# A change to a kernel

A Trainium2 kernel in Tile for eight cores. Each change is traced through the code before it is run; then its result is given, and at the end why.

## The inputs

From the reference program:

~~~python
kernel_name = 'mk_adj_preln_d4_adj_r2_9ab509'
~~~

The reference program's inputs, by name, type and shape, before any split over the cores:

~~~text
x: bfloat16 [128, 128, 256]
adj: bfloat16 [128, 128, 128]
L0_gnn_W1: bfloat16 [512, 256]
L0_gnn_b1: bfloat16 [512]
L0_gnn_gamma: bfloat16 [512]
L0_gnn_beta: bfloat16 [512]
L0_gnn_W2: bfloat16 [256, 512]
L0_gnn_b2: bfloat16 [256]
L1_gnn_W: bfloat16 [256, 256]
L1_gnn_b: bfloat16 [256]
L2_gnn_w: bfloat16 [256, 256]
L2_gnn_a: bfloat16 [256]
L3_gnn_W1: bfloat16 [256, 256]
L3_gnn_b1: bfloat16 [256]
L3_gnn_W2: bfloat16 [256, 256]
L3_gnn_b2: bfloat16 [256]
L3_gnn_W3: bfloat16 [256, 256]
L3_gnn_b3: bfloat16 [256]
~~~

## The kernel

This version passes the check below.

~~~python
from concourse import mybir
import concourse.bass as bass
A = mybir.AluOpType
F = mybir.ActivationFunctionType
BF = mybir.dt.bfloat16
FP = mybir.dt.float32
G = 4
NB = 4
EPS = 1e-5
LAG = 4
def input_shard_spec():
    return {
        "x": (("core_a", "core_b", "hbm"), None, None),
        "adj": (("core_a", "core_b", "hbm"), None, None),
    }
class K:
    def __init__(self, tc, ins, outs, cp, sb, ps):
        self.tc, self.ins, self.outs = tc, ins, outs
        self.nc = tc.nc
        self.cp, self.sb, self.ps = cp, sb, ps
        self.last = {}
        self.n = 0
        self.cur = 3
    RING = {"xn", "xb", "xh", "x1", "x2", "x3", "xc", "th", "z", "tt", "uu", "o", "l0h", "l1h", "l2h", "l3h",
            "l1t", "l2t", "l0aT", "l1aT", "l2aT", "l3aT", "XT", "XU", "s2_", "s3_"}
    def st(self, shape, dt, name, pool=None):
        if pool is not None:
            return pool.tile(shape, dt, name=name)
        base, b = name[:-1], name[-1]
        if base in self.RING:
            return self.sb.tile(shape, dt, name=name, tag=f"ring{b}", bufs=8)
        return self.sb.tile(shape, dt, name=name, tag=name)
    def pt(self, shape=(128, 512), dt=FP):
        self.n += 1
        t = self.ps.tile(list(shape), dt, name=f"p{self.n}", tag=f"bank{self.cur}")
        return t
    def mm(self, tile, out, lhsT, rhs, start=True, stop=True):
        i = self.nc.tensor.matmul(out, lhsT, rhs, start=start, stop=stop)
        self.chain(tile, i)
    def tr(self, tile, out, in_):
        i = self.nc.tensor.transpose(out, in_, self.ident[:])
        self.chain(tile, i)
    def chain(self, tile, i):
        prev = self.last.get(id(tile))
        if prev is not None:
            self.tc.add_manual_dep(
                i.ins, prev.ins.name,
                mybir.DependencyInfo(mybir.DependencyClass.NoSync, mybir.DependencyReason.DATA),
                reason="bank order")
        self.last[id(tile)] = i
        self.keep = getattr(self, "keep", [])
        self.keep.append(tile)
    def load_batch(self, b):
        nc = self.nc
        adjn = self.st([128, G, 128], BF, f"adjn{b}")
        nc.sync.dma_start(out=adjn[:], in_=self.ins["adj"][b * G:(b + 1) * G].rearrange("g c e -> c g e"))
        xn = self.st([128, G, 256], BF, f"xn{b}")
        nc.sync.dma_start(out=xn[:], in_=self.ins["x"][b * G:(b + 1) * G].rearrange("g c d -> c g d"))
        return adjn, xn
    def early(self):
        nc, cp = self.nc, self.cp
        v, g = nc.vector, nc.gpsimd
        st = lambda s, d, n: self.st(s, d, n, cp)
        identf = self.identf = st([128, 128], FP, "identf")
        g.memset(identf[:], 1.0)
        g.affine_select(out=identf[:], in_=identf[:], pattern=[[1, 128]], compare_op=A.is_equal, fill=0.0, base=0, channel_multiplier=-1)
        self.ident = st([128, 128], BF, "ident")
        v.tensor_copy(self.ident[:], identf[:])
        self.ident4 = st([128, G, 128], BF, "ident4")
        for i in range(G):
            v.tensor_copy(self.ident4[:, i, :], self.ident[:])
        self.ones = st([128, 128], BF, "ones")
        v.memset(self.ones[:], 1.0)
        self.mhalf = st([128, G], FP, "mhalf")
        g.memset(self.mhalf[:], -0.5)
    def load_consts(self):
        nc, cp, ins = self.nc, self.cp, self.ins
        st = lambda s, d, n: self.st(s, d, n, cp)
        q = nc.scalar
        self.w1n = st([128, 4, 256], BF, "w1n")
        q.dma_start(out=self.w1n[:], in_=ins["L0_gnn_W1"][:, :].rearrange("(k p) d -> p k d", p=128))
        self.rows = st([16, 128], BF, "rows")
        for nm, lo, n in (("L0_gnn_b1", 0, 4), ("L0_gnn_gamma", 4, 4), ("L0_gnn_beta", 8, 4), ("L3_gnn_b1", 12, 2), ("L3_gnn_b2", 14, 2)):
            q.dma_start(out=self.rows[lo:lo + n, :], in_=ins[nm][:].rearrange("(k p) -> k p", p=128))
        self.w2n = st([128, 2, 512], BF, "w2n")
        q.dma_start(out=self.w2n[:], in_=ins["L0_gnn_W2"][:, :].rearrange("(k p) d -> p k d", p=128))
        def bload(nm):
            t = st([128, 256], BF, nm + "b")
            q.dma_start(out=t[:], in_=ins[nm][:].partition_broadcast(128))
            return t
        self.b2b = bload("L0_gnn_b2")
        def wload(nm):
            t = st([128, 2, 256], BF, nm)
            q.dma_start(out=t[:], in_=ins[nm][:, :].rearrange("(k p) d -> p k d", p=128))
            return t
        self.W_1 = wload("L1_gnn_W")
        self.b4 = st([4, 256], BF, "b4")
        q.dma_start(out=self.b4[:], in_=ins["L1_gnn_b"][:].partition_broadcast(4))
        self.w_2 = wload("L2_gnn_w")
        self.ab = bload("L2_gnn_a")
        self.W3 = [wload(f"L3_gnn_W{i}") for i in (1, 2, 3)]
        self.b3b = bload("L3_gnn_b3")
    def consts(self):
        nc, cp, ins = self.nc, self.cp, self.ins
        v, a, g = nc.vector, nc.scalar, nc.gpsimd
        st = lambda s, d, n: self.st(s, d, n, cp)
        w1n, w2n, rows, b4, ab = self.w1n, self.w2n, self.rows, self.b4, self.ab
        identf = self.identf
        self.sel8 = st([8, G, 128], BF, "sel8")
        s2 = st([8, G], FP, "sel2")
        v.tensor_tensor(s2[:], identf[0:8, 0:4], identf[0:8, 4:8], A.add)
        for i in range(G):
            v.tensor_scalar(self.sel8[:, i, :], self.ones[0:8, :], s2[:, i:i + 1], None, A.mult)
        self.bsel = st([4, G, 256], BF, "bsel")
        for i in range(G):
            v.tensor_scalar(self.bsel[:, i, :], b4[:], identf[0:4, i:i + 1], None, A.mult)
        pr = self.pt([128, 16], BF)
        i = nc.tensor.transpose(pr[:], rows[:], self.ident[0:16, 0:16])
        self.chain(pr, i)
        self.cols = st([128, 16], FP, "cols")
        v.tensor_copy(self.cols[:], pr[:])
        cols = self.cols
        self.W1T = st([128, 2, 512], BF, "W1T")
        for dc in range(2):
            p = self.pt([128, 512], BF)
            for hc in range(4):
                self.tr(p, p[:, hc * 128:(hc + 1) * 128], w1n[:, hc, dc * 128:(dc + 1) * 128])
            a.activation(self.W1T[:, dc, :], p[:], F.Copy)
        W2T = st([128, 4, 256], BF, "W2T")
        for hp in range(2):
            p = self.pt([128, 2, 256], BF)
            for k in range(2):
                for oc in range(2):
                    hc = hp * 2 + k
                    self.tr(p, p[:, k, oc * 128:(oc + 1) * 128], w2n[:, oc, hc * 128:(hc + 1) * 128])
            a.activation(W2T[:, hp * 2:hp * 2 + 2, :], p[:], F.Copy)
        gb = st([128, 4, 128], BF, "gb")
        bb = st([128, 4, 128], BF, "bb")
        for hc in range(4):
            v.tensor_scalar(gb[:, hc, :], self.ones[:], cols[:, 4 + hc:5 + hc], 1.0 / 512, A.mult, A.mult)
            v.tensor_scalar(bb[:, hc, :], self.ones[:], cols[:, 8 + hc:9 + hc], None, A.mult)
        p = self.pt([128, 2, 256])
        for hc in range(4):
            self.mm(p, p[:, 0, :], gb[:, hc, :], W2T[:, hc, :], start=hc == 0, stop=hc == 3)
        for hc in range(4):
            self.mm(p, p[:, 1, :], bb[:, hc, :], W2T[:, hc, :], start=hc == 0, stop=hc == 3)
        cm = st([128, 256], FP, "cm")
        v.tensor_copy(cm[:], p[:, 0, :])
        self.v0 = st([128, 256], FP, "v0")
        v.tensor_copy(self.v0[:], p[:, 1, :])
        self.W2c = st([128, 4, 256], BF, "W2c")
        for hc in range(4):
            v.scalar_tensor_tensor(self.W2c[:, hc, :], W2T[:, hc, :], cols[:, 4 + hc:5 + hc], cm[:], A.mult, A.subtract)
        wac = st([128, 2], FP, "wac")
        scr = st([128, 256], BF, "wascr")
        for k in range(2):
            v.tensor_tensor_reduce(scr[:], self.w_2[:, k, :], ab[:], op0=A.mult, op1=A.add, scale=1.0, scalar=0.0, accum_out=wac[:, k:k + 1])
        hi = st([128, 2], BF, "wahi")
        lo = st([128, 2], FP, "walo")
        hif = st([128, 2], FP, "wahif")
        v.tensor_copy(hi[:], wac[:])
        v.tensor_copy(hif[:], hi[:])
        v.tensor_tensor(lo[:], wac[:], hif[:], A.subtract)
        p = self.pt([128, 2, 128])
        for k in range(2):
            dh = st([128, 2, 128], BF, f"wad{k}")
            v.tensor_scalar(dh[:, 0, :], self.ident[:], hif[:, k:k + 1], None, A.mult)
            v.tensor_scalar(dh[:, 1, :], self.ident[:], lo[:, k:k + 1], None, A.mult)
            self.mm(p, p[:, k, :], self.ones[:], dh[:, 0, :], start=True, stop=False)
            self.mm(p, p[:, k, :], self.ones[:], dh[:, 1, :], start=False, stop=True)
        self.wab = st([128, 256], FP, "wab")
        v.tensor_copy(self.wab[:], p[:].rearrange("p a b -> p (a b)"))
    def ln(self, b, tag, x, extra=None, on_act=False):
        nc = self.nc
        v, a, g = nc.vector, nc.scalar, nc.gpsimd
        s6 = self.st([128, G, 6], FP, f"{tag}s6{b}")
        mv = self.st([128, G, 2], FP, f"{tag}mv{b}")
        for i in range(G):
            v.bn_stats(s6[:, i, :], x[:, i, :])
            v.bn_aggr(mv[:, i, :], s6[:, i, :])
        ve = self.st([128, G], FP, f"{tag}ve{b}")
        v.tensor_scalar(ve[:], mv[:, :, 1], EPS, None, A.add)
        rs = self.st([128, G], FP, f"{tag}rs{b}")
        g.tensor_tensor(rs[:], ve[:], self.mhalf[:], A.pow)
        if extra is not None:
            rs2 = self.st([128, G], FP, f"{tag}rx{b}")
            g.tensor_tensor(rs2[:], rs[:], extra[:], A.mult)
            rs = rs2
        nm = self.st([128, G], FP, f"{tag}nm{b}")
        v.scalar_tensor_tensor(nm[:], mv[:, :, 0], -1.0, rs[:], A.mult, A.mult)
        h = self.st([128, G, 256], BF, f"{tag}h{b}")
        if on_act:
            for i in range(G):
                a.activation(h[:, i, :], x[:, i, :], F.Relu, bias=nm[:, i:i + 1], scale=rs[:, i:i + 1])
        else:
            t = self.st([128, G, 256], BF, f"{tag}t{b}")
            for i in range(G):
                v.tensor_scalar(t[:, i, :], x[:, i, :], rs[:, i:i + 1], nm[:, i:i + 1], A.mult, A.add)
            v.tensor_scalar(h[:], t[:], 0.0, None, A.max)
        return h
    def left(self, b, tag, h, adjm):
        a = self.nc.scalar
        aT = self.st([128, 2, G * 128], BF, f"{tag}aT{b}")
        for dc in range(2):
            p = self.pt([128, G, 128])
            for i in range(G):
                self.mm(p, p[:, i, :], h[:, i, dc * 128:(dc + 1) * 128], adjm[:, i, :])
            a.activation(aT[:, dc, :], p[:].rearrange("p g n -> p (g n)"), F.Copy)
        return aT
    def batch(self, b, adjn, xn):
        nc = self.nc
        v, a, g = nc.vector, nc.scalar, nc.gpsimd
        st, pt, mm = self.st, self.pt, self.mm
        self.cur = b
        one = self.ones[:, 0:1]
        p = pt([128, G, 128], BF)
        for i in range(G):
            self.tr(p, p[:, i, :], adjn[:, i, :])
        adjT = st([128, G, 128], BF, f"adjT{b}")
        a.activation(adjT[:], p[:], F.Copy)
        H = st([128, G, 128], BF, f"H{b}")
        v.tensor_scalar(H[:], adjn[:], 0.0, None, A.not_equal)
        HT = st([128, G, 128], BF, f"HT{b}")
        v.tensor_scalar(HT[:], adjT[:], 0.0, None, A.not_equal)
        A1T = st([128, G, 128], BF, f"A1T{b}")
        v.tensor_tensor(A1T[:], HT[:], self.ident4[:], A.max)
        yield
        self.cur = b
        p = pt([128, 16])
        for i in range(G):
            mm(p, p[:, i:i + 1], H[:, i, :], one)
            mm(p, p[:, 4 + i:5 + i], HT[:, i, :], adjT[:, i, 0:1])
            mm(p, p[:, 8 + i:9 + i], A1T[:, i, :], one)
            mm(p, p[:, 12 + i:13 + i], adjT[:, i, :], one)
        sst = st([128, 16], FP, f"sst{b}")
        v.tensor_copy(sst[:], p[:])
        rc = st([128, 8], FP, f"rc{b}")
        v.tensor_scalar(rc[:], sst[:, 0:8], 2e-38, None, A.max)
        rr = st([128, 8], FP, f"rr{b}")
        v.reciprocal(rr[:], rc[:])
        Dn = st([128, G], FP, f"Dn{b}")
        v.scalar_tensor_tensor(Dn[:], sst[:, 4:8], 0.0, rr[:, 4:8], A.is_gt, A.mult)
        dinv = st([128, G], FP, f"dinv{b}")
        g.tensor_tensor(dinv[:], sst[:, 8:12], self.mhalf[:], A.pow)
        sd = st([128, G], BF, f"sd{b}")
        g.tensor_tensor(sd[:], sst[:, 8:12], dinv[:], A.mult)
        dd = st([128, G, 128], BF, f"dd{b}")
        for i in range(G):
            v.tensor_scalar(dd[:, i, :], self.ident[:], Dn[:, i:i + 1], None, A.mult)
        yield
        p = pt([128, G, 128])
        for i in range(G):
            mm(p, p[:, i, :], H[:, i, :], dd[:, i, :])
        HD = st([128, G, 128], BF, f"HD{b}")
        for i in range(G):
            a.activation(HD[:, i, :], p[:, i, :], F.Copy, scale=rr[:, i:i + 1])
        p = pt([128, G, 128])
        for i in range(G):
            mm(p, p[:, i, :], HT[:, i, :], HD[:, i, :])
        A2 = st([128, G, 128], BF, f"A2{b}")
        a.activation(A2[:], p[:], F.Copy)
        p = pt([4, 128])
        mm(p, p[:], sd[:], self.ident[:])
        sdT = st([4, 128], BF, f"sdT{b}")
        v.tensor_copy(sdT[:], p[:])
        yield
        h = self.ln(b, "l0", xn, on_act=True)
        yield
        xh = st([128, G, 256], BF, f"xh{b}")
        xb = st([128, G, 256], BF, f"xb{b}")
        for i in range(G):
            g.tensor_tensor(xb[:, i, :], xn[:, i, :], self.b2b[:], A.add)
        for i in range(G):
            g.tensor_tensor(xh[:, i, :], xb[:, i, :], h[:, i, :], A.add)
        yield
        aT = self.left(b, "l0", h, A2)
        rT = st([128, 4, 512], BF, f"rT{b}")
        sq = st([128, 4, 512], BF, f"sq{b}")
        for hc in range(4):
            if hc % 2 == 0:
                yield
            p = pt()
            for dc in range(2):
                mm(p, p[:], self.W1T[:, dc, hc * 128:(hc + 1) * 128], aT[:, dc, :], start=dc == 0, stop=dc == 1)
            a.activation(rT[:, hc, :], p[:], F.Relu, bias=self.cols[:, hc:hc + 1])
            if hc % 2:
                v.tensor_tensor(sq[:, hc, :], rT[:, hc, :], rT[:, hc, :], A.mult)
            else:
                g.tensor_tensor(sq[:, hc, :], rT[:, hc, :], rT[:, hc, :], A.mult)
        yield
        ps = pt([128, 8])
        for i in range(G):
            for hc in range(4):
                mm(ps, ps[:, i:i + 1], rT[:, hc, i * 128:(i + 1) * 128], one, start=hc == 0, stop=hc == 3)
        for i in range(G):
            for hc in range(4):
                mm(ps, ps[:, 4 + i:5 + i], sq[:, hc, i * 128:(i + 1) * 128], one, start=hc == 0, stop=hc == 3)
        ms = st([128, 8], FP, f"ms{b}")
        v.tensor_scalar(ms[:], ps[:], 1.0 / 512, None, A.mult)
        pz = []
        for j in range(2):
            p = pt([128, 2, 256])
            for k in range(2):
                i = 2 * j + k
                for hc in range(4):
                    mm(p, p[:, k, :], rT[:, hc, i * 128:(i + 1) * 128], self.W2c[:, hc, :], start=hc == 0, stop=hc == 3)
            pz.append(p)
        m2 = st([128, G], FP, f"m2{b}")
        v.tensor_tensor(m2[:], ms[:, 0:4], ms[:, 0:4], A.mult)
        va = st([128, G], FP, f"va{b}")
        v.tensor_tensor(va[:], ms[:, 4:8], m2[:], A.subtract)
        vb = st([128, G], FP, f"vb{b}")
        v.tensor_scalar(vb[:], va[:], 0.0, EPS, A.max, A.add)
        rs2 = st([128, G], FP, f"rs2{b}")
        g.tensor_tensor(rs2[:], vb[:], self.mhalf[:], A.pow)
        z = st([128, G, 256], BF, f"z{b}")
        for i in range(G):
            v.scalar_tensor_tensor(z[:, i, :], pz[i // 2][:, i % 2, :], rs2[:, i:i + 1], self.v0[:], A.mult, A.add)
        yield
        x1 = st([128, G, 256], BF, f"x1{b}")
        for j in range(2):
            p = pt([128, 2, 256])
            for k in range(2):
                mm(p, p[:, k, :], A2[:, 2 * j + k, :], z[:, 2 * j + k, :])
            v.tensor_tensor(x1[:, 2 * j:2 * j + 2, :], p[:], xh[:, 2 * j:2 * j + 2, :], A.add)
        yield
        h = self.ln(b, "l1", x1, extra=dinv)
        yield
        aT = self.left(b, "l1", h, A1T)
        yield
        th = st([128, G, 256], BF, f"th{b}")
        x2 = st([128, G, 256], BF, f"x2{b}")
        for j in range(2):
            p = pt([128, 2, 256])
            for k in range(2):
                i = 2 * j + k
                mm(p, p[:, k, :], sdT[:], self.bsel[:, i, :], start=True, stop=False)
                for dc in range(2):
                    mm(p, p[:, k, :], aT[:, dc, i * 128:(i + 1) * 128], self.W_1[:, dc, :], start=False, stop=dc == 1)
                a.activation(th[:, i, :], p[:, k, :], F.Tanh, scale=dinv[:, i:i + 1])
            v.tensor_tensor(x2[:, 2 * j:2 * j + 2, :], x1[:, 2 * j:2 * j + 2, :], th[:, 2 * j:2 * j + 2, :], A.add)
        yield
        h = self.ln(b, "l2", x2)
        yield
        s4 = st([128, G], FP, f"s4{b}")
        for i in range(G):
            scr = st([128, 256], BF, f"scr{b}")
            v.tensor_tensor_reduce(scr[:], h[:, i, :], self.wab[:], op0=A.mult, op1=A.add, scale=1.0, scalar=0.0, accum_out=s4[:, i:i + 1])
        s8 = st([128, 8], BF, f"s8{b}")
        v.tensor_copy(s8[:, 0:4], s4[:])
        v.tensor_tensor(s8[:, 4:8], s4[:], s8[:, 0:4], A.subtract)
        p = pt([8, 128])
        mm(p, p[:], s8[:], self.ident[:])
        sT = st([8, 128], BF, f"sT{b}")
        v.tensor_copy(sT[:], p[:])
        p = pt([128, G, 128])
        for i in range(G):
            mm(p, p[:, i, :], self.sel8[:, i, :], sT[:], start=True, stop=False)
            mm(p, p[:, i, :], sT[:], self.sel8[:, i, :], start=False, stop=True)
        yield
        tt = st([128, G, 128], FP, f"tt{b}")
        a.activation(tt[:], p[:], F.Tanh, scale=0.125)
        uu = st([128, G, 128], FP, f"uu{b}")
        v.scalar_tensor_tensor(uu[:], tt[:], 0.1, tt[:], A.mult, A.max)
        ee = st([128, G, 128], BF, f"ee{b}")
        a.activation(ee[:], uu[:], F.Exp, scale=8.0)
        AT = st([128, G, 128], BF, f"AT{b}")
        v.tensor_tensor(AT[:], ee[:], adjT[:], A.mult)
        yield
        p = pt([128, G])
        for i in range(G):
            mm(p, p[:, i:i + 1], AT[:, i, :], one)
        r1 = st([128, G], FP, f"r1{b}")
        v.reciprocal(r1[:], p[:])
        ra = st([128, G], FP, f"ra{b}")
        v.tensor_tensor(ra[:], r1[:], sst[:, 12:16], A.mult)
        aT = self.left(b, "l2", h, AT)
        yield
        x3 = st([128, G, 256], BF, f"x3{b}")
        for j in range(2):
            p = pt([128, 2, 256])
            for k in range(2):
                i = 2 * j + k
                for dc in range(2):
                    mm(p, p[:, k, :], aT[:, dc, i * 128:(i + 1) * 128], self.w_2[:, dc, :], start=dc == 0, stop=dc == 1)
                v.scalar_tensor_tensor(x3[:, i, :], p[:, k, :], ra[:, i:i + 1], x2[:, i, :], A.mult, A.add)
        yield
        h = self.ln(b, "l3", x3, on_act=True)
        xc = st([128, G, 256], BF, f"xc{b}")
        for i in range(G):
            g.tensor_tensor(xc[:, i, :], x3[:, i, :], self.b3b[:], A.add)
        yield
        aT = self.left(b, "l3", h, adjT)
        yield
        XT = st([128, 2, G * 128], BF, f"XT{b}")
        for hc in range(2):
            p = pt()
            for dc in range(2):
                mm(p, p[:], self.W3[0][:, dc, hc * 128:(hc + 1) * 128], aT[:, dc, :], start=dc == 0, stop=dc == 1)
            a.activation(XT[:, hc, :], p[:], F.Relu, bias=self.cols[:, 12 + hc:13 + hc])
        yield
        sup = self.support(b, "s2", XT, self.W3[1])
        yield
        XT = st([128, 2, G * 128], BF, f"XU{b}")
        for hc in range(2):
            p = pt([128, G, 128])
            for i in range(G):
                mm(p, p[:, i, :], sup[:, i, hc * 128:(hc + 1) * 128], adjT[:, i, :])
            a.activation(XT[:, hc, :], p[:].rearrange("p g n -> p (g n)"), F.Relu, bias=self.cols[:, 14 + hc:15 + hc])
        yield
        sup = self.support(b, "s3", XT, self.W3[2])
        yield
        o = st([128, G, 256], BF, f"o{b}")
        for j in range(2):
            p = pt([128, 2, 256])
            for k in range(2):
                mm(p, p[:, k, :], adjT[:, 2 * j + k, :], sup[:, 2 * j + k, :])
            v.tensor_tensor(o[:, 2 * j:2 * j + 2, :], p[:], xc[:, 2 * j:2 * j + 2, :], A.add)
        self.gather(b, o, self.io)
    def support(self, b, tag, XT, W):
        sup = self.st([128, G, 256], BF, f"{tag}_{b}")
        for j in range(2):
            p = self.pt([128, 2, 256])
            for k in range(2):
                i = 2 * j + k
                for hc in range(2):
                    self.mm(p, p[:, k, :], XT[:, hc, i * 128:(i + 1) * 128], W[:, hc, :], start=hc == 0, stop=hc == 1)
            self.nc.scalar.activation(sup[:, 2 * j:2 * j + 2, :], p[:], F.Copy)
        return sup
    def gather(self, b, o, ep):
        tc, nc = self.tc, self.nc
        every = ep.tile([128, 8, G * 256], BF, name=f"every{b}", tag="every", bufs=2)
        with tc.collective(replica_groups=[list(range(8))], shared_outs=[every[:]], sems=1) as cc:
            (recv,) = cc.sems
            inc = cc.remote_dma_broadcast_einops(every[:], o[:].rearrange("p g d -> p (g d)"), remote_sem=recv, repeat="R p f -> S p R f")
            cc.wait_inc(recv, inc, acquire=[every[:]])
        ov = self.outs[0][:, :, :].rearrange("(r q) c d -> c r q d", r=8)
        for r in range(8):
            nc.sync.dma_start(out=ov[:, r, b * G:(b + 1) * G, :], in_=every[:, r, :].rearrange("p (g d) -> p g d", g=G))
def kernel(tc, ins, outs):
    with (
        tc.sbuf_pool(name="cp", bufs=1) as cp,
        tc.sbuf_pool(name="io", bufs=1) as io,
        tc.sbuf_pool(name="sb", bufs=1) as sb,
        tc.tile_pool(name="ps", bufs=2, space=bass.MemoryType.PSUM) as ps,
    ):
        k = K(tc, ins, outs, cp, sb, ps)
        k.io = io
        k.early()
        loads = [k.load_batch(0)]
        k.load_consts()
        loads += [k.load_batch(b) for b in range(1, NB)]
        bt = [k.batch(b, *loads[b]) for b in range(NB)]
        order = sorted((step + LAG * b, b) for b in range(NB) for step in range(40))
        for n, (_, b) in enumerate(order):
            if n == 4:
                k.cur = 3
                k.consts()
            k.cur = b
            next(bt[b], None)
~~~

## The check

Each version is built for the chip and then run in the instruction-level simulator with its race detector on. The run must end, and the outputs must be finite and agree with the reference within bounds. A version can fail by a data race, a semaphore race, a deadlock, NaN or inf, wrong values, a read of memory that it has not written, or a refusal by the build. The simulator fills memory that was never written with NaN and refuses most reads of bytes that still belong to an earlier tile. Tile gives a tile its slot at its first write; tiles of one tag take their slots in the order in which the code first writes them, while other ready work may be reordered; a deadlock over slots is found when the kernel is built. The race detector takes semaphore waits and drains, with what follows from them, as order. Queue order serves between TensorE's matmuls and transposes, except in the row-tile case below; on another engine it does not order a compute instruction's write after an earlier compute instruction's read, whatever the distance. It also counts as data races, when nothing orders them, two engines on one PSUM bank and 32-partition quadrant, reads included; two matmuls from different row tiles of one tiling mode into one bank and quadrant; and two Pool instructions in which different Q7 cores both read or both write the same 16 partitions, the cores being counted from each operand's start partition. A wait on an engine's compute instruction covers its earlier compute instructions. Most reads of SBUF or PSUM bytes last written under another tensor's name are refused, padding included.

## Change 1, to the kernel above

~~~diff
--- before.py
+++ after.py
@@ -1,5 +1,6 @@
 from concourse import mybir
 import concourse.bass as bass
+from concourse.libnrt import PhysicalAddress, get_dma_mask_from_physical, logical_to_physical_core_id
 A = mybir.AluOpType
 F = mybir.ActivationFunctionType
 BF = mybir.dt.bfloat16
@@ -28,7 +29,9 @@
             return pool.tile(shape, dt, name=name)
         base, b = name[:-1], name[-1]
         if base in self.RING:
-            return self.sb.tile(shape, dt, name=name, tag=f"ring{b}", bufs=8)
+            return self.sb.tile(shape, dt, name=name, tag=f"ring{b}", bufs=7)
+        if base in ("sq", "H", "HT", "dd", "HD"):
+            return self.sb.tile(shape, dt, name=name, tag=base, bufs=2)
         return self.sb.tile(shape, dt, name=name, tag=name)
     def pt(self, shape=(128, 512), dt=FP):
         self.n += 1
@@ -427,16 +430,30 @@
                     self.mm(p, p[:, k, :], XT[:, hc, i * 128:(i + 1) * 128], W[:, hc, :], start=hc == 0, stop=hc == 1)
             self.nc.scalar.activation(sup[:, 2 * j:2 * j + 2, :], p[:], F.Copy)
         return sup
-    def gather(self, b, o, ep):
-        tc, nc = self.tc, self.nc
-        every = ep.tile([128, 8, G * 256], BF, name=f"every{b}", tag="every", bufs=2)
-        with tc.collective(replica_groups=[list(range(8))], shared_outs=[every[:]], sems=1) as cc:
-            (recv,) = cc.sems
-            inc = cc.remote_dma_broadcast_einops(every[:], o[:].rearrange("p g d -> p (g d)"), remote_sem=recv, repeat="R p f -> S p R f")
-            cc.wait_inc(recv, inc, acquire=[every[:]])
+    def open_gather(self, io):
+        self.lands = [io.tile([128, 7, G * 256], BF, name=f"land{b}") for b in range(NB)]
+        self.coll = self.tc.collective(replica_groups=[list(range(8))], shared_outs=[t[:] for t in self.lands], sems=NB)
+        return self.coll
+    def gather(self, b, o, io):
+        tc, nc, cc, land = self.tc, self.nc, self.cc, self.lands[b]
+        of = o[:].rearrange("p g d -> p (g d)")
         ov = self.outs[0][:, :, :].rearrange("(r q) c d -> c r q d", r=8)
-        for r in range(8):
-            nc.sync.dma_start(out=ov[:, r, b * G:(b + 1) * G, :], in_=every[:, r, :].rearrange("p (g d) -> p g d", g=G))
+        recv = cc.sems[b]
+        for arm in tc.SwitchCoreId([mybir.EngineType.Pool], n=512):
+            rank = arm.logical % 8
+            first = arm.logical - rank
+            phys = [logical_to_physical_core_id(first + r, arm.node_id_4, trn_type="TRN2") for r in range(8)]
+            masks = [get_dma_mask_from_physical(p, phys[0]) for p in phys]
+            if rank:
+                pa = PhysicalAddress.from_phys(phys[0], node_id=arm.node_id_4)
+                cc.remote_dma(land[:, rank - 1, :], of, remote_sem=recv, pid=pa.pnc, routing_id=pa.rid, dma_engine_mask=masks[rank])
+            else:
+                if b == 0:
+                    cc.wait_entry_barrier(synchronizes=[land[:]])
+                cc.wait_inc(recv, sum(bin(m).count("1") for m in masks[1:]), acquire=[land[:]])
+        nc.sync.dma_start(out=ov[:, 0, b * G:(b + 1) * G, :], in_=o[:])
+        for r in range(1, 8):
+            nc.sync.dma_start(out=ov[:, r, b * G:(b + 1) * G, :], in_=land[:, r - 1, :].rearrange("p (g d) -> p g d", g=G))
 def kernel(tc, ins, outs):
     with (
         tc.sbuf_pool(name="cp", bufs=1) as cp,
@@ -451,10 +468,11 @@
         k.load_consts()
         loads += [k.load_batch(b) for b in range(1, NB)]
         bt = [k.batch(b, *loads[b]) for b in range(NB)]
-        order = sorted((step + LAG * b, b) for b in range(NB) for step in range(40))
-        for n, (_, b) in enumerate(order):
-            if n == 4:
-                k.cur = 3
-                k.consts()
-            k.cur = b
-            next(bt[b], None)
+        with k.open_gather(io) as k.cc:
+            order = sorted((step + LAG * b, b) for b in range(NB) for step in range(40))
+            for n, (_, b) in enumerate(order):
+                if n == 4:
+                    k.cur = 3
+                    k.consts()
+                k.cur = b
+                next(bt[b], None)
~~~

### Trace

1. Hunks in order.
 - Import: three names from `concourse.libnrt`.
 - `st`: tag `ring{b}` goes from 8 buffers to 7. `sq`, `H`, `HT`, `dd`, `HD` lose their per-batch tags, and each base becomes one tag with 2 buffers over four batches.
 - `gather`: the `every` tiles (2 buffers of [128, 8, 1024] BF) and their broadcast go. `open_gather` makes four `land{b}` tiles of [128, 7, 1024] BF and one collective with 4 semaphores. `gather` switches on core id on Pool: a nonzero rank sends to `phys[0]`, rank zero waits. Eight output DMAs on SP follow outside the switch.
 - `kernel`: the schedule loop is nested in the collective.

2. Space, per partition. `every` held 2 × 8 × 1024 × 2 = 32768 B. `land` holds 4 × 7 × 1024 × 2 = 57344 B, so growth is 24576 B. The ring gives back 4 × 2048 = 8192. `sq` is [4, 512] BF = 4096 B, and two fewer give 8192. `H`, `HT`, `dd`, `HD` are 1024 B each, and two fewer of four tags give 8192. The savings are 24576 B, so the net change is 0 and the passing total stands.

3. Do the four `land` tiles share one slot, with `io` at `bufs=1`? The names are distinct, `land0` to `land3`. The constants are made by the same form, `pool.tile(shape, dt, name=name)`, in `cp` with `bufs=1`, and `identf`, `ident` and `ones` live together there. A tag shared by them could not hold that, so each name has its own slot.

4. Can seven ring buffers deadlock? First writes in one batch run: xn 1, l0h 2, xb 3, xh 4, l0aT 5, z 6, x1 7, l1t 8, l1h 9, l1aT 10, th 11, x2 12, l2t 13, l2h 14, tt 15, uu 16, l2aT 17, x3 18, l3h 19, xc 20, l3aT 21, XT 22, s2_ 23, XU 24, s3_ 25, o 26. Even with strict rotation, tile n needs tile n-7 released.
 - First trips: l1t (8) needs xn, whose last reader is the `xb` add, before x1. l1h (9) needs l0h, last read by `xh` and `left`.
 - Middle: th (11) needs xh, last read in forming x1 (7). l2h (14) needs x1, last read in forming x2 (12).
 - Late: l3h (19) needs x2, last read by the x3 writes (18). XU (24) needs l2aT, also finished at 18. x3 is needed by l3h and xc, and tile 25 comes after both. o (26) needs l3h, last read by l3aT. xc (20) stays to the end and nothing needs its slot.
 Every release precedes its claimant in the code order, so there is no cycle.

5. Shared tags with two buffers: batch b starts at key 4b. `H2` is first written at key 8. `H0` is last read in the `HD` matmul at key 2. `HT0`, `dd0` and `HD0` are also finished in that step. `HD2` comes at key 10, `HD3` at key 14 against `HD1` finished by key 6. `sq0` is written at keys 6 and 7 and read at key 8; `sq2` comes at keys 14 and 15, `sq3` follows `sq1` likewise. The base test cannot catch other names: `sd0` has base `sd`, `s2_0` is in `RING`. These tags close with the code order of `order`.

6. The receive count on rank 0. `masks = [get_dma_mask_from_physical(p, phys[0]) for p in phys]` and the wait is for the sum of set bits in `masks[1:]`. Each sender r uses `dma_engine_mask=masks[r]` and the same `recv = cc.sems[b]`. One semaphore serves one batch, and the wait takes the total of all seven senders, so no partial total can pass for it. The Trainium skill's DMA page says a local DMA always fills to 16 and that each engine's increment lands after that engine's data; whether a masked remote DMA posts exactly one per set bit lies in an unprinted helper.

7. Can rank 0's Pool wait block for ever? Rank 0 waits at b = 0 for seven sends, and its later batches on Pool (`pow`, `xb`, `xc`) stand behind it. Senders need their own `o`, which depends only on local inputs, and the entry barrier. Rank 0 takes that barrier explicitly before its first wait; its peers' part sits inside `cc.remote_dma`, unprinted. No printed edge makes a sender wait on rank 0's later batches, so no cycle shows.

8. Removed waits. The old `wait_inc(recv, inc, acquire=[every[:]])` ran on every core, after a broadcast with pattern `R p f -> S p R f` that filled all eight rows on every core. The new wait exists only in the `else` arm. The source `o` is ring tile 26 of 26, so no later tile of its tag overwrites it during a send.

9. Who writes `land` on each core? For rank 1: `pa = PhysicalAddress.from_phys(phys[0], ...)`, so `cc.remote_dma(land[:, 0, :], of, ...)` lands on core 0. For rank 4 it is `land[:, 3, :]` of core 0; for rank 7, `land[:, 6, :]` of core 0. All seven rows of core 0 are covered. On cores 1 to 7, no send targets them, there is no memset, and no local copy enters `land`.

10. Who reads `land`? The loop `for r in range(1, 8): nc.sync.dma_start(out=ov[:, r, ...], in_=land[:, r - 1, :]...)` stands outside the `SwitchCoreId` loop, so every core executes it. On core 0 the bytes arrived and were acquired. On core 4, row 0 of `land0` and all the others were never written. Could older bytes stand there? Each `land` has its own slot from the start, so the content is the NaN fill. Its copy goes to rows r = 1 to 7 of that core's output.

11. Row zero on the other cores: `ov[:, 0, ...]` is filled from the local `o`, so core 4 puts its own shard where rank 0's belongs. This would be finite but wrong, in addition to step 10. Both vanish only if outputs and reads outside core 0 go unexamined; no printed line restricts the output to core 0.

12. PSUM and compute: the consts insertion and `k.cur` settings are unchanged by the nesting, and the pools remain open around the collective.

13. Weighing. Slots, bytes and rank 0's own path close. The fault on the printed lines is certain on every schedule: cores 1 to 7 copy `land` rows that nobody wrote. It is met at batch 0's output DMA, before any comparison of values. NaN in those cores' outputs is its consequence, and the misplaced row 0 comes later still. The main doubt is whether only core 0 is judged, in which case the rooted gather is sound. The forecast is a failure by a read of never-written memory.

Verdict before the run: it reads memory that it has not written, or goes out of bounds (chance of passing: 40 in 100).

### Result

The version read memory that it had not written, or went out of bounds.

~~~text
concourse.bass_interp.WorkerFailure: Worker process crashed during simulation: 3 (exit code 1), 6 (exit code 1), 8 (exit code 1)
Worker 3 raised RuntimeError: Attempt to read data for sbuf tensor land0_164 (id: 31) accessed memory that's uninitialized
(The other workers' errors are in this exception's `raised`, and on stderr.)
~~~

## Trying a fix

Steps 9 and 10 found this fault. Worker 3's error names `land0_164`, the batch 0 tile that only core 0 receives; workers 6 and 8 also crashed, with their texts left out. Step 11's misplaced row 0 is the same slip. Only the root may make the copies that read `land`, so they belong in its arm.

~~~diff
--- before.py
+++ after.py
@@ -452,7 +452,7 @@
                     cc.wait_entry_barrier(synchronizes=[land[:]])
                 cc.wait_inc(recv, sum(bin(m).count("1") for m in masks[1:]), acquire=[land[:]])
-        nc.sync.dma_start(out=ov[:, 0, b * G:(b + 1) * G, :], in_=o[:])
-        for r in range(1, 8):
-            nc.sync.dma_start(out=ov[:, r, b * G:(b + 1) * G, :], in_=land[:, r - 1, :].rearrange("p (g d) -> p g d", g=G))
+                nc.gpsimd.dma_start(out=ov[:, 0, b * G:(b + 1) * G, :], in_=o[:])
+                for r in range(1, 8):
+                    nc.gpsimd.dma_start(out=ov[:, r, b * G:(b + 1) * G, :], in_=land[:, r - 1, :].rearrange("p (g d) -> p g d", g=G))
 def kernel(tc, ins, outs):
     with (
~~~

Cores 1 to 7 no longer read `land`, and core 0's copies wait for its arm's receive count. The copies move to Pool because the switch covers only that engine; no tile grows. Peers need nothing from core 0 after the entry barrier, so its waiting Pool closes no cycle. The main risks are outputs of other cores being compared, the unprinted mask count, and the handling of DMAs inside the many arms. A pass is somewhat more likely than not. Chance of passing: 64 in 100.

The patched version passed the check.

The run confirms that with all eight copies in the root's arm the check passes, though the patched version was not run on a chip. It cures the fault: peers no longer read `land`. Of core 0's copies, only the seven that read `land` wait for the receive count; the row 0 copy reads only `o`. It gives up SP as issuer, so core 0's Pool now waits for its peers before later batches' work. Moving row 0 was not tested alone. Listing SP in the switch would likely let the copies stay on `nc.sync`.

## Why change 1 failed

The rule that decides is the check's: a `dma_start`'s read of SBUF bytes that nothing has written, neither the core itself nor a peer's send, fails, whether or not its result is used. Before the change, the broadcast filled all eight rows of `every` on every core, so copies outside any arm were safe. `cc.wait_inc` in one arm could not replace that: it announces a count and delivers no bytes to the peers.

On a chip (not run) nothing in these lines would hang. The peers would copy leftover SBUF bytes into their own output rows, which the patched version never writes, while core 0's rows would be right. So likely only the checker objects, provided those peers' outputs are unused.

The trace in hindsight. Steps 9 and 10 decided it.

Step 7 is false for the version it traces: "its later batches on Pool (`pow`, `xb`, `xc`) stand behind it". There `cc.wait_inc` executes nothing and holds no engine; later users of `land` wait, and those were issued from SP. In the patched version the copies are Pool DMAs, so later Pool work on core 0 does stand behind them.

Step 13 is false in "in which case the rooted gather is sound". The patched version writes no output row on cores 1 to 7 and passes, so those outputs evidently are not held to the reference, yet the failing version's reads there were refused.

Step 13 is also false in "NaN in those cores' outputs is its consequence": the simulator refused the read itself, so no NaN from it reached an output.

Step 11's misplaced row 0 is gone from the patched version, so the run does not show it harmful. Steps 6 and 7 left the mask counts and the peers' barrier to unprinted helpers; the pass bears both out for this run. The byte sums of step 2 recount correctly to net 0.

To carry over. When an all-core broadcast becomes a gather to one core, check that no core reads a part of the landing buffer that nothing has written on that core. A read after the join runs on every core, even where nothing arrived; placing it in the receiver's arm is one remedy.
